# A change to a kernel

A Trainium2 kernel in raw Bass. Each change is traced through the code before it is run; then its result is given, and at the end why.

## The inputs

The reference program's inputs, by name, type and shape:

~~~text
x: float32 [4, 1024, 1024]
fside_BxSxS_0: float32 [4, 1024, 1024]
cond_512: float32 [4, 256]
L0_cond_w: float32 [1024]
L0_cond_u: float32 [1024]
L0_ffn_workspace: float32 [16, 1024]
L0_ffn_compete_w: float32 [16, 1024]
L0_ffn_compete_b: float32 [16]
L0_ffn_write_w: float32 [1024, 1024]
L0_ffn_write_b: float32 [1024]
L0_ffn_in_proj_w: float32 [3072, 1024]
L0_ffn_in_proj_b: float32 [3072]
L0_ffn_out_proj_w: float32 [1024, 1024]
L0_ffn_out_proj_b: float32 [1024]
L0_ffn_ig_w: float32 [1, 1024]
L0_ffn_ig_b: float32 [1]
L0_ffn_norm_pre_w: float32 [1024]
L0_ffn_norm_post_w: float32 [1024]
~~~

## The kernel

This version passes the check below. Parts that the changes do not touch are left out, as marked.

~~~python
import concourse.bass as bass
from concourse import mybir
from contextlib import ExitStack
fp32 = mybir.dt.float32
bf16 = mybir.dt.bfloat16
ALU = mybir.AluOpType
ACT = mybir.ActivationFunctionType
AXX = mybir.AxisListType.X
AXXY = mybir.AxisListType.XY
P = 128
B, T, C = 4, 1024, 1024
TD = 256
S, K = 16, 4
H = C // 64
NC = C // P
NT = B * NC
BS = B * S
HS = H * S
HP = H // 2
Q = 4
TQ = T // Q
# ... lines 22 to 26 left out
def wait(eng, sem, count):
    if not (isinstance(count, int) and count <= 0):
        eng.wait_ge(sem, count)
def exists(n):
    return not isinstance(n, int) or 0 <= n < NT
def over_tiles(eng, body, lag):
# ... lines 33 to 35 left out
    with eng.Fori(fill // 2, NT // 2 - 1) as j:
# ... lines 37 to 40 left out
def build(nc, xT, kT, x, cond, w_cols, u_cols, work_t, cw_cols, npre_cols, npost_cols, cb_col, wr_T, wr_b, wq, wk_T,
          wv_T, bq_cols, bk_cols, bv_cols, wo_T, wo_b, npost, out):
    with ExitStack() as ctx:
        def sb(name, shape, dt=fp32):
            return ctx.enter_context(nc.sbuf_tensor(name, shape, dt))
        def sem(name):
            return ctx.enter_context(nc.semaphore(name))
        x0T_d = nc.dram_tensor("x0T_scratch", [NT, P, T], fp32).ap()
        x1T_d = nc.dram_tensor("x1T_scratch", [NT, P, C], fp32).ap()
        A_d = nc.dram_tensor("A_scratch", [B, HP, P, NC * 32], fp32).ap()
        Bm_d = nc.dram_tensor("B_scratch", [B, 2, P, C], fp32).ap()
        sb_d = nc.dram_tensor("score_bias_scratch", [B, HP, 32], fp32).ap()
        xn_d = [nc.dram_tensor(f"x{t}_natural_scratch", [2 * B * T, C // 2], fp32).ap() for t in range(2)]
        rows_in = [[sem(f"rows_in_{t}_{k}") for k in range(K)] for t in range(2)]
        xn_out = [[sem("x0_natural_out")], [sem("x1_natural_out_even"), sem("x1_natural_out_odd")]]
# ... lines 56 to 70 left out
        bqc = sb("bqc", [P, HP])
        bkc = sb("bkc", [P, HP])
        bvc = sb("bvc", [P, HP])
# ... lines 74 to 78 left out
        lgT = sb("lgT", [P, T])
        rstd = sb("rstd", [P, TQ])
        hstat = sb("hstat", [P, 4])
        work = sb("work", [P, 18944])
        def cut(at, n):
            return work[:, at:at + n]
        banks = [ctx.enter_context(nc.psum_tensor(f"bank{i}", [P, 2 * 512], fp32)) for i in range(4)]
        decay = sb("decay", [P, NT])
        decay2 = banks[3][:, 512:512 + NT]
        cin = sem("const_in")
        c_id = sem("const_ident")
        c_dve = sem("const_dve")
        c_act = sem("const_act")
        condb = cut(16384, B * TD)
        cwraw = cut(18432, NC * S)
        cond_sems = []
        cond_ctx = ExitStack()
        def csem(name):
            cond_sems.append(cond_ctx.enter_context(nc.semaphore(name)))
            return cond_sems[-1]
        k_in = [csem("k_in_even"), csem("k_in_odd")]
        r_in = [csem(f"r_in_{i}") for i in range(3)]
        kbuf = [cut(1024 * i, T) for i in (0, 1)]
        rbuf = [cut(1024 * i, T) for i in (2, 3, 15)]
        def constants_sp(sp):
# ... lines 104 to 109 left out
            sp.dma_start(rbuf[0], xT[0, :, :]).then_inc(r_in[0], 16)
            sp.dma_start(kbuf[1], kT[1, :, :]).then_inc(k_in[1], 16)
            for n in (1, 2):
                sp.dma_start(rbuf[n], xT[n, :, :]).then_inc(r_in[n], 16)
# ... lines 114 to 170 left out
        ek = [cut(1024 * i, T) for i in (4, 5)]
        eu = [cut(1024 * i, T) for i in (6, 7)]
        late = [xres[:, n, :, :].rearrange("p a c -> p (a c)") for n in (NT - 2, NT - 1)]
        ekv, euv = cut(8192, T), [late[0], cut(9216, T)]
        gfk, gfv = cut(10240, T), [cut(11264, T), late[1]]
        den = [cut(1024 * i, T) for i in (12, 13)]
        x0T = cut(14336, T)
        diag = [cut(18432 + P * i, P) for i in (0, 1)]
        lgacc = cut(17408, B * TQ).rearrange("p (b t) -> p b t", b=B)
        ps_num, ps_den, ps_nat = banks[0], banks[1], banks[2]
        ps_lg, ps_ss = banks[3][:, 0:TQ], banks[3][:, TQ:2 * TQ]
        head_sems, tail_sems = {}, {}
        def stage_sem(held, name):
# ... lines 184 to 196 stand in the diff
        prek_ok, prev_ok, gfk_ok, gfv_ok = csem("prek_ok"), csem("prev_ok"), csem("gfk_ok"), csem("gfv_ok")
        sumk_ok, den_ok, guard_ok, l2_ok = csem("sumk_ok"), csem("den_ok"), csem("guard_ok"), csem("l2_ok")
        s_ok, y_ok, euv_used, num_ok = csem("s_ok"), csem("y_ok"), csem("euv_used"), csem("num_ok")
        x0_ok, sq_ok, nat_ok, nat_ev = csem("x0_ok"), csem("sq_ok"), csem("nat_ok"), csem("nat_ev")
        lg_ok, lg_ev = csem("lg_ok"), csem("lg_ev")
        rln_ok, rstd_ok = csem("rln_ok"), csem("rstd_ok")
        with nc.Block() as block:
            @block.sync
            def _(sp):
# ... lines 206 to 212 left out
                for n in range(NT):
# ... lines 214 to 222 left out
                    if n > 0 and n + 2 < NT:
                        wait(sp, s_ok, n)
                        sp.dma_start(rbuf[(n + 2) % 3], xT[n + 2, :, :]).then_inc(r_in[(n + 2) % 3], 16)
                    if n > 1:
                        store_natural(n - 2)
                    if n > 0:
                        wait(sp, x0_ok, n)
                        sp.dma_start(x0T_d[n - 1, :, :], x0T).then_inc(x0_out, 16)
# ... lines 231 to 237 left out
                wait(sp, euv_ok, NT)
                first_piece(sp, 0, 1)
                wait(sp, prek_ok, 2 * NT)
                first_piece(sp, 1, 1)
                wait(sp, den_ok, NT)
                first_piece(sp, 1, 3)
                store_natural(NT - 2)
                wait(sp, s_ok, NT)
                first_piece(sp, 0, 3)
# ... lines 247 to 253 stand in the diff
                constants_act(act)
                for i in range(NT + 3):
                    if i < NT:
                        wait(act, k_in[i % 2], (i // 2 + 1) * 16)
                        wait(act, euv_ok, i - 1)
                        wait(act, den_ok, i - 1)
                        nc.scalar.activation(eu[i % 2], kbuf[i % 2], ACT.Exp, bias=ucol[:, i:i + 1])\
                            .then_inc(eu_ok, 1)
                        r = rbuf[i % 3]
# ... lines 263 to 305 left out
            def _(dve):
                constants_dve(dve)
                def half(dst, src, d, done, x, y):
                    nc.vector.scalar_tensor_tensor(dst[:, x], src[:, y], d, src[:, x], ALU.mult, ALU.add)\
                        .then_inc(done, 1)
                def forward(v, d2, done):
                    nc.vector.tensor_tensor_scan(v[:, od], d2, v[:, od], 0.0, ALU.mult, ALU.add).then_inc(done, 1)
                def backward(v, d2, done):
                    back = v[:, ev][:, ::-1]
                    nc.vector.tensor_tensor_scan(back, d2, back, 0.0, ALU.mult, ALU.add).then_inc(done, 1)
# ... lines 316 to 324 left out
                for n in range(NT + 1):
# ... lines 326 to 346 left out
                    if n > 0:
                        wait(dve, y_ok, n)
                        wait(dve, num_ok, n)
                        wait(dve, x0_out, (n - 1) * 16)
# ... lines 351 to 366 left out
            def _(pool):
# ... lines 368 to 389 left out
            def _(pe):
                pe.wait_ge(c_id, 8)
                def add(ps, w, v, at, start):
                    n = v.shape[-1]
                    return nc.tensor.matmul(ps[:, at:at + n], w, v, start=start, stop=not start,
                                            skip_group_check=True)
                for n in range(NT + 1):
# ... lines 397 to 412 left out
                    if n > 0:
                        wait(pe, x0_ok, n)
                        wait(pe, nat_ev, n - 1)
                        for tc in range(NC):
                            last = nc.tensor.transpose(ps_nat[:, tc * P:(tc + 1) * P], x0T[:, tc * P:(tc + 1) * P],
                                                       ident[:])
                        last.then_inc(nat_ok, 1)
# ... lines 420 to 424 left out
                    if n > 0:
# ... lines 426 to 429 left out
                        for ps, w, v in ((ps_lg, cwz[:, c, :], x0T), (ps_ss, sumsq_w[:], den[1 - p])):
                            for q in range(Q):
                                last = nc.tensor.matmul(ps[32 * q:32 * q + 32, :], w, v[:, q * TQ:(q + 1) * TQ],
                                                        start=(c == 0 and ps is ps_lg), stop=(c == NC - 1),
                                                        skip_group_check=True)
                        last.then_inc(lg_ok, 1)
        CH = C // 2
        rowsG = [cut(8192 + CH * k, CH) for k in range(K)]
        Xb = cut(16384, CH)
        XbT = cut(14336, NC * BS).rearrange("p (c s) -> p c s", c=NC)
        wbb, tsum = cut(14848, CH), cut(15360, CH)
# ... lines 441 to 453 stand in the diff
        lognat.append(sb("lognat7", [P, P])[:].rearrange("p (b h s) -> p b h s", b=B, h=2))
        ws, npb = cut(16896, CH), cut(17920, C)
        brows = cut(17408, CH)
        obias = lgT
        def load_bias(sp, t, b):
            wait(sp, bias_in[t], 16 * b)
            sp.dma_start(sbias[:, b % 2, :], sb_d[b:b + 1, :, :].rearrange("o h r -> o (h r)").broadcast_to([P, HS]))\
                .then_inc(bias_in[t], 16)
        xTb = [cut(at, 1024).rearrange("p (c t) -> p c t", c=NC) for at in (3072, 2048)]
        xT_in = [[sem(f"xT_in_{t}_even"), sem(f"xT_in_{t}_odd")] for t in range(2)]
        def load_x(sp, t, b, tc, m, p):
            if t == 0:
                src = x0T_d[b * NC:(b + 1) * NC, :, bass.ds(tc * P, P)].rearrange("c p t -> p c t")
            else:
                src = x1T_d[m, :, :].rearrange("p (c t) -> p c t", c=NC)
            sp.dma_start(xTb[p], src).then_inc(xT_in[t][p], 16)
        b_out = [{g: sem(f"B_out_{t}_{g[0]}_{g[1]}") for g in stageB} for t in range(2)]
        def head(t):
# ... lines 472 to 479 stand in the diff
            xbt_ps, xbt_ok, wr_ps, t1_ok, t2_ok = (hsem(x) for x in ("XbT_ps", "XbT", "write_ps", "t1", "t2"))
            ssq_ok, ln_ok, rs_ok, ws_ok, wst_ps = (hsem(x) for x in ("ssq", "ln", "rstd", "ws", "wsT_ps"))
            wsT_ok, kk_ps, kz, kk_ok, vv_ps, vv_ok = (hsem(x) for x in ("wsT", "kk_ps", "kkz0", "kk", "vv_ps", "vv"))
            ss_ps, kn_ok, vn_ok, kt_ps, vt_ps = (hsem(x) for x in ("ssq_ps", "kk_nat", "vv_nat", "kkT_ps", "vvT_ps"))
            prod_ps, ev_a, ev_d, sb_ps, sb_ok = (hsem(x) for x in ("prod_ps", "ev_act", "ev_dve", "sb_ps", "sb"))
            grp_ps, grp_d, grp_a, ob_zero, ob_in = (hsem(x) for x in ("B_ps", "B_dve", "B_act", "bias_zero", "bias_in"))
# ... lines 486 to 491 stand in the diff
                if i >= 0:
                    eng.wait_ge(ev_d if i % 2 else ev_a, 2 * (i // 2 + 1))
            def group_bank(g):
                return banks[1 + g % 3]
            def wait_group(eng, g):
                if g >= 4:
                    eng.wait_ge(grp_a, g - 3)
                elif g >= 0:
                    eng.wait_ge(grp_d, g + 1)
            def keep_warm(ps, n):
                for _ in range(n):
                    nc.tensor.matmul(ps[:, 0:512], ident[:], xres[:, 0, 0:4, :], start=True, stop=True)
# ... lines 504 to 511 stand in the diff
                    sp.wait_ge(g_in[K - 1], 16)
                    for h in range(2):
                        half = slice(CH * h, CH * h + CH)
                        sp.dma_start(wbb[64 * h:64 * h + 64, :], wr_b[half].rearrange("(o c) -> o c", o=1)
                                     .broadcast_to([BS, CH])).then_inc(c_in, 16)
                        if t == 0:
                            sp.dma_start(ws[64 * h:64 * h + 64, :], work_t[:, half]).then_inc(c_in, 16)
                    if t == 0:
# ... lines 520 to 530 stand in the diff
                                     brows[::32, P * g:P * g + P].rearrange("j (b s) -> j b s", b=B))\
                            .then_inc(st_s, 16)
# ... lines 533 to 539 stand in the diff
                        if b >= 2:
                            wait_group(sp, g)
                            sp.dma_start(Bm_d[b, k, :, :], stageB[k, b]).then_inc(b_out[t][k, b], 16)
# ... lines 543 to 551 stand in the diff
                        for q in range(Q):
                            for b in range(B):
                                last = nc.tensor.matmul(psB[32 * b:32 * b + 32, q * TQ:(q + 1) * TQ],
                                                        dup[:, q, :, :], lgacc[:, b, :], start=True, stop=True,
                                                        skip_group_check=True)
                        last.then_inc(lgt_ps, 1)
                    keep_warm(psX, 8)
                    for k in range(1, K):
                        pe.wait_ge(xb_ok, k)
                        keep_warm(psX, 2 if k == 1 else 1)
                    pe.wait_ge(xb_ok, K)
                    for j in range(4):
# ... lines 564 to 584 stand in the diff
                    pe.wait_ge(ssq_ok, 1)
                    for h in range(2):
                        for k in range(2):
                            last = nc.tensor.matmul(psT[64 * h:64 * h + 64, 0:1], ident[:, 64 * k:64 * k + 64],
                                                    hstat[:, 0:1], start=(k == 0), stop=(k == 1),
# ... lines 590 to 601 stand in the diff
                    pe.wait_ge(kk_ok, 4)
                    for hp in range(HP):
                        r0 = 32 * (hp % 4)
                        last = nc.tensor.matmul(psK[r0:r0 + 1, hp // 4 * P:(hp // 4 + 1) * P], bqc[:, hp:hp + 1],
                                                kkz[:, hp, :, :], start=True, stop=True, skip_group_check=True)
                    last.then_inc(sb_ps, 1)
                    pe.wait_ge(vn_ok, 1)
                    unfold(psW, nat[1], vt_ps)
# ... lines 610 to 617 stand in the diff
                                                    start=True, stop=True)
# ... lines 619 to 629 stand in the diff
                            for j in range(4):
                                last = nc.tensor.matmul(group_bank(g)[32 * j:32 * j + 32, cols],
                                                        vvz[:, 4 * k + j, b, :], ring[k][:, j, cols],
# ... lines 633 to 647 stand in the diff
                    eng.wait_ge(grp_ps, g + 1)
# ... lines 649 to 658 stand in the diff
                @block.gpsimd
                def _(pool):
                    for s in cond_sems if t == 0 else tail_sems.values():
                        pool.sem_clear(s)
# ... lines 663 to 668 stand in the diff
                            .then_inc(g_in[k], 16)
                    nc.gpsimd.memset(obias[:], 0.0).then_inc(ob_zero, 1)
                @block.scalar
                def _(act):
                    nc.scalar.preload_act_table_set("natural_log_exp_and_others")
                    act.wait_ge(sel_ok, 2)
                    nc.scalar.activation(top8[:, 8:12], top8[:, 8:12], ACT.Exp, bias=top8[:, 12:13],
                                         accum_out=top8[:, 13:14]).then_inc(e4_ok, 1)
                    act.wait_ge(t2_ok, 1)
                    nc.scalar.activation(nat[0], tsum, ACT.Square, accum_out=hstat[:, 0:1]).then_inc(ssq_ok, 1)
                    act.wait_ge(ss_ps, 1)
                    nc.scalar.activation(hstat[:, 1:2], psT[:, 0:1], ACT.Ln, bias=tiny[:, 2:3], scale=1.0 / C)\
# ... lines 681 to 696 stand in the diff
                def _(dve):
                    logit = psB[:, :] if t == 0 else lgT[:]
                    if t == 0:
                        dve.wait_ge(lgt_ps, 1)
                    nc.vector.max(top8[:, 0:8], logit).then_inc(dtop, 1)
                    dve.wait_ge(dtop, 1)
                    nc.vector.max_index(idx8[:], top8[:, 0:8], logit).then_inc(dtop, 1)
                    dve.wait_ge(dtop, 2)
                    nc.vector.tensor_scalar(gidx[:], idx8[:, 0:K], 2.0, base[:, 0:1], ALU.mult, ALU.add)\
# ... lines 706 to 720 left out
                        nc.vector.scalar_tensor_tensor(Xb, rowsG[k], top8[:, 8 + k:9 + k], Xb, ALU.mult, ALU.add)\
                            .then_inc(xb_ok, 1)
                    dve.wait_ge(xbt_ps, 1)
                    for h in range(2):
                        nc.vector.tensor_copy(
                            XbT[:, 4 * h:4 * h + 4, :].rearrange("p j (b s) -> p j b s", b=B),
                            psA[:, 0:512].rearrange("p (j b h s) -> p j b h s", j=4, b=B, h=2)[:, :, :, h, :])\
                            .then_inc(xbt_ok, 1)
                    dve.wait_ge(xb_ok, K)
# ... lines 730 to 736 stand in the diff
                    nc.vector.tensor_tensor(wsT.rearrange("p (h j) x -> p j h x", h=2),
                                            psC.rearrange("p (j h x) -> p j h x", j=4, h=2),
                                            npostc[:].rearrange("p (h j o) -> p j h o", h=2, o=1)
                                            .broadcast_to([P, 4, 2, BS]), ALU.mult).then_inc(wsT_ok, 1)
                    dve.wait_ge(rs_ok, 1)
                    if t == 0:
                        dve.wait_ge(np_in, 16)
                    for h in range(2):
                        rows = slice(64 * h, 64 * h + 64)
# ... lines 746 to 749 left out
                    for ps, z, bias, have, done in ((psT, kkz, bkc, kt_ps, kk_ok), (psW, vvz, bvc, vt_ps, vv_ok)):
                        dve.wait_ge(have, 1)
                        for h in range(2):
                            for e in range(2):
                                rows = slice(64 * e, 64 * e + 64)
                                nc.vector.tensor_tensor(
                                    z[rows, 4 * h:4 * h + 4, :, S * e:S * e + S],
                                    ps[rows, :].rearrange("p (j g b s) -> p j g b s", j=4, g=2, b=B)[:, :, h, :, :],
                                    bias[rows, 4 * h:4 * h + 4].rearrange("p (h o i) -> p h o i", o=1, i=1)
                                    .broadcast_to([64, 4, B, S]), ALU.add).then_inc(done, 1)
                        if z is kkz:
                            dve.wait_ge(sb_ps, 1)
                            nc.vector.tensor_copy(brows[:, 0:2 * P], psK[:, 0:2 * P]).then_inc(sb_ok, 1)
                    for i in range(1, HP, 2):
                        copy_product(dve, nc.vector.tensor_copy, i)
                    dve.wait_ge(ob_in, 16)
                    for g in range(4):
                        nc.vector.tensor_tensor(group_home(dve, g), group_bank(g)[:, :], obias[:], ALU.add)\
                            .then_inc(grp_d, 1)
        x1s = [cut(4096 + 1024 * i, 1024) for i in (0, 1)]
        y = cut(6144, C)
        sc = [cut(7168 + 256 * i, 256) for i in (0, 1)]
        att, attT = cut(7680, 256), cut(7936, 256)
        x1T, lp = cut(8192, C), cut(9216, P)
        xo = [cut(8192, C), cut(9216, C)]
        junks = [cut(9344, 512).bitcast(bf16), cut(16384, 512).bitcast(bf16)]
        stat = sb("stat", [P, 8])
        mx, den16 = sb("mx", [P, H]), sb("den16", [P, H])
        def tail(t):
            first = t == 0
            junk = junks[t]
            def tsem(name):
                return stage_sem(tail_sems, f"tail_{name}")
            x1_out, xo_in = (
                [tsem(f"{v}_even"), tsem(f"{v}_odd")] for v in ("x1_out", "xo_in"))
            sc_ps, mx_ok, sub_ok, e_ok, sum_ok, rc_ok, att_ok = (
                tsem(v) for v in ("scores_ps", "max", "sub", "exp", "sum", "rcp", "att"))
            bias_ok, mat_in = tsem("bias"), tsem("matrices_in")
            at_ps, at_ev, o_ps, y_ok, ssq_ok, ln_ok, rs_ok, x1_ok = (
# ... lines 789 to 796 stand in the diff
                fin = tsem("final")
            def wait_Bm(eng):
                for g in b_out[t]:
                    eng.wait_ge(b_out[t][g], 16)
            ps_s = [banks[0][:, 0:256], banks[0][:, 512:768]]
            ps_at, ps_l = banks[1][:, 0:256], banks[1][:, 512:640]
            ps_l2, ps_lt = banks[1][:, 640:672], banks[1][:, 768:768 + P]
            ps_o, ps_x = banks[2], banks[3]
            rcp, mxp = (den16[:], mx[:]) if first else (banks[3][:, 512:528], banks[3][:, 528:544])
            def turned(m):
                return m - (NT - NC) + 1
            def tiles(eng, body, lag):
# ... lines 809 to 811 left out
                else:
                    over_tiles(eng, body, lag)
            with nc.Block() as block:
                @block.sync
                def _(sp):
                    def store(m, p):
                        if first:
                            wait(sp, x1_ok, m + 1)
                            sp.dma_start(xn_d[1].rearrange("(m p h) c -> m p (h c)", m=NT, h=2)[m, :, :], x1s[p])\
                                .then_inc(xn_out[1][p], 16)
                            wait(sp, xt_ev, m + 1)
                            sp.dma_start(x1T_d[m, :, :], x1T).then_inc(x1T_out, 16)
                        else:
                            wait(sp, fin, m + 1)
                            sp.dma_start(out[m, :, :], x1s[p]).then_inc(x1_out[p], 16)
                    def load_residual(m, p):
                        if not first:
# ... lines 829 to 842 stand in the diff
                                step(b, tc, b * NC + tc, tc % 2)
                        else:
                            with sp.Fori(0, 2) as j:
                                for p in range(2):
                                    step(b, j * 2 + p, j * 2 + (b * NC + p), p)
                        for tc in range(4, NC):
                            if 2 <= b + 1 < B:
                                i, part = (b + 1) % 2, tc % 2
                                if tc == 4:
                                    wait(sp, o_ps, NC * b)
                                    wait(sp, mat_in, 64 * (b - 1))
                                if tc < 6:
                                    sp.dma_start(Amat[:, i, 4 * part:4 * part + 4, :],
# ... lines 856 to 868 left out
                    for m in range(NT - 4, NT):
                        if first and m == NT - 2:
                            wait(sp, sc_ps, NT)
                            for slot in (2, 0):
                                for a in (2, 3):
                                    first_piece(sp, slot, a)
# ... lines 875 to 877 left out
                            first_piece(sp, 1, 3)
                        store(m, m % 2)
                        if m + 2 < NT:
                            load_residual(m + 2, m % 2)
                    if first:
                        first_piece(sp, 1, 2)
                        for p in range(2):
                            wait(sp, xt_ps, NT - 1 + p)
                            wait(sp, saved, NT - 1 + p)
# ... lines 887 to 893 stand in the diff
                @block.tensor
                def _(pe):
                    def scores(m, p, part):
                        i = m // NC % 2
                        if part == 0:
                            wait(pe, bias_in[t], (m // NC + 1) * 16)
                            wait(pe, xT_in[t][p], (m // 2 + 1) * 16)
                            wait(pe, bias_ok, m - 1)
                        for c in range(4 * part, 4 * part + 4):
                            last = nc.tensor.matmul(ps_s[p], xTb[p][:, c, :], Amat[:, i, :, c * 32:c * 32 + 32],
                                                    start=(c == 0), stop=(c == NC - 1))
                        if part == 1:
                            last.then_inc(sc_ps, 1)
                    def body(m, p):
                        if exists(m + 1):
                            scores(m + 1, 1 - p, 0)
                        if exists(m):
                            wait(pe, att_ok, m + 1)
                            wait(pe, at_ev, m)
                            for k in range(2):
                                last = nc.tensor.transpose(ps_at[:, k * P:(k + 1) * P], att[:, k * P:(k + 1) * P],
                                                           ident[:])
                            last.then_inc(at_ps, 1)
                        if first and exists(m - 3) and turned(m - 3) > 0:
                            wait(pe, l_ok, m - 2)
# ... lines 919 to 921 left out
                        if exists(m + 1):
                            scores(m + 1, 1 - p, 1)
                        if exists(m):
# ... lines 925 to 927 left out
                            for k in range(2):
                                for h in range(2):
                                    cols = slice(512 * h, 512 * h + 512)
                                    last = nc.tensor.matmul(ps_o[:, cols], attT[:, k * P:(k + 1) * P],
                                                            Bmat[k][:, i, cols], start=(k == 0), stop=(k == 1),
                                                            skip_group_check=True)
                            last.then_inc(o_ps, 1)
                        if first and exists(m - 2):
                            wait(pe, xt_ev, m - 1)
                            wait(pe, l_ok, m - 2)
                            wait(pe, lt_ev, turned(m - 3))
                            for c in range(NC):
                                q = c % Q
                                last = nc.tensor.matmul(ps_l[32 * q:32 * q + 32, :], cwz[:, c, :],
                                                        x1T[:, c * P:(c + 1) * P], start=(c < Q), stop=(c >= Q),
                                                        skip_group_check=True)
                            last.then_inc(l_ps, 1)
                        if first and exists(m - 1):
                            wait(pe, x1_ok, m)
                            for c in range(NC):
                                last = nc.tensor.transpose(ps_x[:, c * P:(c + 1) * P],
                                                           x1s[1 - p][:, c * P:(c + 1) * P], ident[:])
                            last.then_inc(xt_ps, 1)
# ... lines 951 to 958 stand in the diff
                    def submax(m, p):
                        s3 = sc[p].rearrange("p (h s) -> p h s", h=H)
                        wait(dve, sc_ps, m + 1)
                        wait(dve, bias_in[t], (m // NC + 1) * 16)
                        nc.vector.tensor_tensor(sc[p], ps_s[p], sbias[:, m // NC % 2, :], ALU.add)\
                            .then_inc(bias_ok, 1)
                        wait(dve, bias_ok, m + 1)
                        nc.vector.tensor_reduce(mxp, s3, AXX, ALU.max).then_inc(mx_ok, 1)
                        wait(dve, mx_ok, m + 1)
# ... lines 968 to 970 left out
                    def body(m, p):
# ... lines 972 to 982 left out
                        if first and exists(m - 3):
                            n = m - 3
                            wait(dve, l2_ps, m - 2)
                            wait(dve, rs2_ok, m - 2)
                            nc.vector.tensor_scalar(lognat[n % NC][:, n // NC, :, :],
                                                    ps_l2.rearrange("p (h s) -> p h s", h=2),
                                                    stat2[1 - p][:, 2:3], None, ALU.mult).then_inc(l_ok, 1)
# ... lines 990 to 999 left out
                        if exists(m - 1):
# ... lines 1001 to 1003 left out
                            else:
                                wait(dve, xn_out[1][1 - p], (m - 1) // 2 * 16)
                                wait(dve, saved, m - 2)
                                wait(dve, xt_ps, m - 2)
                                wait(dve, ssq2_ok, m - 2)
# ... lines 1009 to 1013 left out
                def _(act):
# ... lines 1015 to 1018 left out
                    def body(m, p):
# ... lines 1020 to 1023 left out
                        if first and exists(m - 3) and turned(m - 3) > 0:
                            tc = (m - 3) % NC
                            wait(act, lt_ps, turned(m - 3))
                            nc.scalar.activation(lgT[:, tc * P:(tc + 1) * P], ps_lt, ACT.Copy)\
# ... lines 1028 to 1038 left out
                        if first and exists(m - 2):
                            wait(act, l_ps, m - 1)
                            nc.scalar.activation(lp, ps_l, ACT.Copy).then_inc(lp_ok, 1)
                        if first and exists(m - 1):
                            q = stat2[1 - p]
                            wait(act, x1_ok, m)
                            wait(act, l_ok, m - 2)
                            nc.scalar.activation(junk, x1s[1 - p], ACT.Square, accum_out=q[:, 0:1])\
                                .then_inc(ssq2_ok, 1)
                            wait(act, ssq2_ok, m)
                            nc.scalar.activation(q[:, 1:2], q[:, 0:1], ACT.Ln, bias=tiny[:, 2:3],
                                                 scale=1.0 / C).then_inc(ln2_ok, 1)
                            wait(act, ln2_ok, m)
                            nc.scalar.activation(q[:, 2:3], q[:, 1:2], ACT.Exp, scale=-0.5).then_inc(rs2_ok, 1)
                            wait(act, xt_ps, m)
                            wait(act, l_ps, m - 1)
                            wait(act, x1T_out, (m - 1) * 16)
                            nc.scalar.activation(x1T, ps_x[:, :], ACT.Copy).then_inc(xt_ev, 1)
# ... lines 1057 to 1060 left out
                if first:
                    @block.gpsimd
                    def _(pool):
                        for s in head_sems.values():
# ... lines 1065 to 1070 left out
                else:
                    @block.gpsimd
                    def _(pool):
# ... lines 1074 to 1084 left out
def kernel(**inputs):
# ... lines 1086 to 1093 left out
    order = np.concatenate([np.arange(0, T, 2), np.arange(1, T, 2)])
    x, k = i["x"][:, order, :], i["fside_BxSxS_0"][:, order, :]
    ipw, ipb = i["L0_ffn_in_proj_w"], i["L0_ffn_in_proj_b"]
    arrays = {
        "xT": x.transpose(0, 2, 1).reshape(NT, P, T),
# ... lines 1099 to 1110 left out
        "wq": chunked(ipw[:C]),
        "wk_T": chunked(ipw[C:2 * C].T),
        "wv_T": chunked(ipw[2 * C:].T),
# ... lines 1114 to 1116 left out
        "wo_T": chunked(i["L0_ffn_out_proj_w"].T),
# ... lines 1118 to 1130 left out
~~~

## The check

Each version is built for the chip and then run in the instruction-level simulator with its race detector on. The run must end, and the outputs must be finite and agree with the reference within bounds. A version can fail by a data race, a semaphore race, a deadlock, NaN or inf, wrong values, a read of memory that it has not written, or a refusal by the build. The simulator fills memory that was never written with NaN and refuses most reads of bytes that still belong to an earlier tile. The race detector takes semaphore waits and drains, with what follows from them, as order. Queue order serves between TensorE's matmuls and transposes, except in the row-tile case below; on another engine it does not order a compute instruction's write after an earlier compute instruction's read, whatever the distance. It also counts as data races, when nothing orders them, two engines on one PSUM bank and 32-partition quadrant, reads included; two matmuls from different row tiles of one tiling mode into one bank and quadrant; and two Pool instructions in which different Q7 cores both read or both write the same 16 partitions, the cores being counted from each operand's start partition. A wait on an engine's compute instruction covers its earlier compute instructions. Most reads of SBUF or PSUM bytes last written under another tensor's name are refused, padding included.

## Change 1, to the kernel above

~~~diff
--- before.py
+++ after.py
@@ -184,13 +184,12 @@
             if name not in held:
                 held[name] = sem(name)
             return held[name]
-        w_in = [stage_sem(head_sems, f"head_weights_in_{i}") for i in range(3)]
-        first_in = [stage_sem(head_sems, f"head_first_weights_in_{i}") for i in range(3)]
+        w_in = [[stage_sem(head_sems, f"head_weights_in_{i}_{a}") for a in range(4)] for i in range(3)]
         ring = [cut(at, 4096).rearrange("p (a c) -> p a c", a=4) for at in (0, 4096, 10240)]
         def first_piece(sp, slot, a):
             w, i = ((wr_T, 0), (wr_T, 1), (wk_T, 0))[slot]
-            sp.dma_start(ring[slot][:, a, :], w[:, 4 * i + a, :]).then_inc(first_in[slot], 16)
-        x0_out = csem("x0_out")
+            sp.dma_start(ring[slot][:, a, :], w[:, 4 * i + a, :]).then_inc(w_in[slot][a], 16)
+        x0_out = sem("x0_out")
         kc_ok, ek_ok, eu_ok = csem("kc_ok"), csem("ek_ok"), csem("eu_ok")
         er_raw, er_ok, l1_ok = csem("er_raw"), csem("er_ok"), csem("l1_ok")
         dg_ok, ekv_ok, euv_ok = csem("diag_ok"), csem("ekv_ok"), csem("euv_ok")
@@ -247,7 +246,6 @@
                 wait(sp, x0_ok, NT)
                 sp.dma_start(x0T_d[NT - 1, :, :], x0T).then_inc(x0_out, 16)
                 store_natural(NT - 1)
-                sp.wait_ge(x0_out, 16 * NT)
             @block.scalar
             def _(act):
                 nc.scalar.preload_act_table_set("natural_log_exp_and_others")
@@ -441,13 +439,15 @@
         nat = [cut(14336, CH), cut(14848, CH)]
         kkz = cut(8192, 1024).rearrange("p (h b s) -> p h b s", h=HP, b=B)
         vvz = cut(9216, 1024).rearrange("p (h b s) -> p h b s", h=HP, b=B)
-        stageA = [cut(14336 + 512 * i, 512) for i in range(4)]
-        stageB = {(0, 2): cut(8192, 1024), (0, 3): cut(8192, 1024), (1, 2): cut(2048, 1024), (1, 3): cut(8192, 1024)}
+        stageA = [cut(14336 + 512 * i, 512) for i in range(5)]
+        NA = len(stageA)
+        stageB = {(0, 2): cut(8192, 1024), (0, 3): cut(8192, 1024), (1, 2): lgT[:], (1, 3): cut(8192, 1024)}
         groups = [(0, 2), (0, 0), (0, 1), (0, 3), (1, 2), (1, 3), (1, 0), (1, 1)]
         Amat = cut(10240, 4096).rearrange("p (i h x) -> p i h x", i=2, h=HP)
         Bmat = [cut(at, 2048).rearrange("p (i x) -> p i x", i=2) for at in (14336, 0)]
         sbias = sb("sbias", [P, 2, HS])
         bias_in = [sem("score_bias_in_0"), sem("score_bias_in_1")]
+        x1T_out = sem("x1T_out")
         wsT = cut(16384, NC * BS).rearrange("p (c x) -> p c x", c=NC)
         lognat = [cut(at, P).rearrange("p (b h s) -> p b h s", b=B, h=2)
                   for at in (16384, 16512, 16640, 16768, 9856, 9984, 10112)]
@@ -472,8 +472,9 @@
             def hsem(name):
                 return stage_sem(head_sems, f"head_{name}")
             c_in, np_in, st_s = hsem("constants_in"), hsem("npost_in"), hsem("bias_out")
-            wo_in = [hsem(f"wo_in_{i}") for i in range(4)]
-            st_a = [hsem(f"A_out_{i}") for i in range(4)]
+            wo_in = [hsem(f"wo_in_{i}") for i in range(HP)]
+            st_a = [hsem(f"A_out_{i}") for i in range(NA)]
+            sc_ps = stage_sem(tail_sems, "tail_scores_ps")
             lgt_ps, lgT_ok, dtop, sel_ok, idx_ok = (hsem(x) for x in ("lgt_ps", "lgT", "top", "sel", "index"))
             g_in = rows_in[t]
             e4_ok, w4_ok, xb_ok = (hsem(x) for x in ("e4", "w4", "Xb"))
@@ -486,6 +487,8 @@
             psA, psB, psX, ps3 = banks[0], banks[1], banks[3], banks[2]
             psC, psK = ps3[:, 0:512], ps3[:, 512:1024]
             psW, psT = psB[:, 0:512], psB[:, 512:1024]
+            stream = ((0, wk_T, 1, wr_ps, 0, 2), (1, wv_T, 0, wr_ps, 1, 2), (2, wv_T, 1, kk_ps, 0, 2),
+                      (0, wq, 0, kk_ps, 1, 3), (1, wq, 1, vv_ps, 0, 3))
             def prod(i):
                 return banks[(0, 3)[i % 2]]
             def wait_product(eng, i):
@@ -504,8 +507,6 @@
             with nc.Block() as block:
                 @block.sync
                 def _(sp):
-                    def piece(slot, w, i):
-                        sp.dma_start(ring[slot], w[:, 4 * i:4 * i + 4, :]).then_inc(w_in[slot], 16)
                     if t == 0:
                         for a in range(4):
                             first_piece(sp, 2, a)
@@ -520,11 +521,12 @@
                         sp.dma_start(npb, npost.rearrange("(o c) -> o c", o=1).broadcast_to([P, C])).then_inc(np_in, 16)
                     sp.wait_ge(ob_zero, 1)
                     sp.dma_start(obias[0:S, :], wo_b.rearrange("(o c) -> o c", o=1).broadcast_to([S, C])).then_inc(ob_in, 16)
-                    for slot, w, i, free, count in ((0, wk_T, 1, wr_ps, 1),
-                                                    (1, wv_T, 0, wr_ps, 2), (2, wv_T, 1, kk_ps, 1),
-                                                    (0, wq, 0, kk_ps, 2), (1, wq, 1, vv_ps, 1)):
-                        sp.wait_ge(free, count)
-                        piece(slot, w, i)
+                    for n, (slot, w, i, free, used, load) in enumerate(stream):
+                        for a in range(4):
+                            sp.wait_ge(free, 4 * used + a + 1)
+                            if n > 0:
+                                sp.wait_ge(w_in[stream[n - 1][0]][a], 16 * stream[n - 1][5])
+                            sp.dma_start(ring[slot][:, a, :], w[:, 4 * i + a, :]).then_inc(w_in[slot][a], 16)
                     sp.wait_ge(sb_ok, 1)
                     for g in range(2):
                         sp.dma_start(sb_d[:, 4 * g:4 * g + 4, :].rearrange("b j s -> j b s"),
@@ -533,7 +535,7 @@
                     for i in range(HP):
                         wait_product(sp, i)
                         sp.dma_start(A_d[2:B, i, :, :].rearrange("b p x -> p b x"),
-                                     stageA[i % 4].rearrange("p (b x) -> p b x", b=2)).then_inc(st_a[i % 4], 16)
+                                     stageA[i % NA].rearrange("p (b x) -> p b x", b=2)).then_inc(st_a[i % NA], 16)
                     sp.wait_ge(st_s, 32)
                     load_bias(sp, t, 0)
                     for g, (k, b) in enumerate(groups):
@@ -543,9 +545,11 @@
                         if g == 3:
                             load_bias(sp, t, 1)
                             sp.wait_ge(grp_ps, 4)
-                            load_x(sp, t, 0, 0, 0, 0)
-                    for i in range(4):
-                        sp.wait_ge(st_a[i], 16 * 2)
+                            sp.wait_ge(x0_out if t == 0 else x1T_out, 16 * NT)
+                            for m in range(2):
+                                load_x(sp, t, 0, m, m, m)
+                    for i in range(NA):
+                        sp.wait_ge(st_a[i], 16 * ((HP - 1 - i) // NA + 1))
                 @block.tensor
                 def _(pe):
                     if t == 0:
@@ -564,21 +568,21 @@
                         last = nc.tensor.transpose(psA[:, j * P:(j + 1) * P], Xb[:, j * P:(j + 1) * P], ident[:])
                     last.then_inc(xbt_ps, 1)
                     pe.wait_ge(xbt_ok, 2)
-                    def project(ps, xT, i, slot, done):
+                    def project(ps, xT, i, slot, load, done):
                         for c in range(4 * i, 4 * i + 4):
+                            pe.wait_ge(w_in[slot][c % 4], 16 * load)
                             for q in range(Q):
                                 last = nc.tensor.matmul(
                                     ps[32 * q:32 * q + 32, :], xT[:, c, 32 * (q % 2):32 * (q % 2) + 32],
                                     ring[slot][:, c % 4, CH * (q // 2):CH * (q // 2) + CH],
                                     start=(c == 0), stop=(c == NC - 1), skip_group_check=True)
-                        last.then_inc(done, 1)
+                            last.then_inc(done, 1)
                     def unfold(ps, src, done):
                         for j in range(4):
                             last = nc.tensor.transpose(ps[:, j * P:(j + 1) * P], src[:, j * P:(j + 1) * P], ident[:])
                         last.then_inc(done, 1)
                     for i in range(2):
-                        pe.wait_ge(first_in[i], 16 * 4)
-                        project(psW, XbT, i, i, wr_ps)
+                        project(psW, XbT, i, i, 1, wr_ps)
                     keep_warm(psX, 1)
                     pe.wait_ge(t2_ok, 1)
                     unfold(psC, tsum, wst_ps)
@@ -590,12 +594,10 @@
                                                     skip_group_check=True)
                     last.then_inc(ss_ps, 1)
                     pe.wait_ge(wsT_ok, 1)
-                    for i, slot, done, count in ((0, 2, first_in, 4), (1, 0, w_in, 1)):
-                        pe.wait_ge(done[slot], 16 * count)
-                        project(psK, wsT, i, slot, kk_ps)
+                    for i, slot, load in ((0, 2, 1), (1, 0, 2)):
+                        project(psK, wsT, i, slot, load, kk_ps)
                     for i, slot in ((0, 1), (1, 2)):
-                        pe.wait_ge(w_in[slot], 16)
-                        project(psC, wsT, i, slot, vv_ps)
+                        project(psC, wsT, i, slot, 2, vv_ps)
                         if i == 0:
                             pe.wait_ge(kn_ok, 1)
                             unfold(psT, nat[0], kt_ps)
@@ -610,8 +612,7 @@
                     for hp in range(HP):
                         ps = prod(hp)
                         wait_product(pe, hp - 2)
-                        if hp % 4 == 0:
-                            pe.wait_ge(w_in[hp // 4], 16 * 2)
+                        pe.wait_ge(w_in[hp // 4][hp % 4], 16 * 3)
                         for c in range(NC):
                             last = nc.tensor.matmul(ps[:, c * P:(c + 1) * P],
                                                     ring[hp // 4][:, hp % 4, c * P:(c + 1) * P], kkz[:, hp, :, :],
@@ -619,11 +620,12 @@
                         last.then_inc(prod_ps, 1)
                     pe.wait_ge(vv_ok, 4)
                     pe.wait_ge(sb_ok, 1)
-                    wait_product(pe, HP - 1)
                     for g, (k, b) in enumerate(groups):
                         if g % 4 == 0:
-                            for i in range(2):
-                                pe.wait_ge(wo_in[2 * k + i], 16)
+                            for j in range(4):
+                                pe.wait_ge(wo_in[4 * k + j], 16)
+                        if g == 2:
+                            wait_product(pe, HP - 1)
                         wait_group(pe, g - 3)
                         for h in range(2):
                             cols = slice(CH * h, CH * h + CH)
@@ -633,15 +635,21 @@
                                                         start=True, stop=True, skip_group_check=True)
                         last.then_inc(grp_ps, 1)
                     wait_product(pe, HP - 2)
-                    keep_warm(banks[0], 3)
+                    wait_product(pe, HP - 1)
+                    pe.wait_ge(bias_in[t], 16)
+                    pe.wait_ge(xT_in[t][0], 16)
+                    for c in range(NC):
+                        last = nc.tensor.matmul(banks[0][:, 0:HS], xTb[0][:, c, :], Amat[:, 0, :, c * 32:c * 32 + 32],
+                                                start=(c == 0), stop=(c == NC - 1))
+                    last.then_inc(sc_ps, 1)
                 def copy_product(eng, copy, i):
                     eng.wait_ge(prod_ps, i + 1)
                     done, ps = ev_d if i % 2 else ev_a, prod(i)
                     new = ps[:, :].rearrange("p (c b r) -> p b c r", c=NC, b=B)
                     copy(Amat[:, :, i, :].rearrange("p b (c r) -> p b c r", c=NC), new[:, 0:2, :, :])\
                         .then_inc(done, 1)
-                    wait(eng, st_a[i % 4], 16 * (i // 4))
-                    copy(stageA[i % 4].rearrange("p (b c r) -> p b c r", b=2, c=NC), new[:, 2:B, :, :])\
+                    wait(eng, st_a[i % NA], 16 * (i // NA))
+                    copy(stageA[i % NA].rearrange("p (b c r) -> p b c r", b=2, c=NC), new[:, 2:B, :, :])\
                         .then_inc(done, 1)
                 def group_home(eng, g):
                     k, b = groups[g]
@@ -649,10 +657,12 @@
                     if b < 2:
                         if k == 0:
                             for j in (2 * b, 2 * b + 1):
-                                eng.wait_ge(st_a[j], 16 * 2)
+                                eng.wait_ge(st_a[j], 16 * ((HP - 1 - j) // NA + 1))
                         return Bmat[k][:, b, :]
                     if (k, b) == (0, 3):
                         eng.wait_ge(b_out[t][0, 2], 16)
+                    if (k, b) == (1, 2):
+                        eng.wait_ge(grp_d, 4)
                     if (k, b) == (1, 3):
                         eng.wait_ge(b_out[t][0, 3], 16)
                     return stageB[k, b]
@@ -663,6 +673,8 @@
                     pool.wait_ge(idx_ok, 1)
                     for done in xn_out[t]:
                         pool.wait_ge(done, 16 * NT // len(xn_out[t]))
+                    if t == 1:
+                        pool.wait_ge(x1T_out, 16 * NT)
                     for k in range(K):
                         pool.indirect_dma_start(out=rowsG[k], out_offset=None, in_=xn_d[t],
                                                 in_offset=bass.IndirectOffsetOnAxis(ap=gidx[:, k:k + 1], axis=0))\
@@ -681,16 +693,16 @@
                         .then_inc(ln_ok, 1)
                     act.wait_ge(ln_ok, 1)
                     nc.scalar.activation(hstat[:, 2:3], hstat[:, 1:2], ACT.Exp, scale=-0.5).then_inc(rs_ok, 1)
-                    act.wait_ge(kk_ps, 2)
+                    act.wait_ge(kk_ps, NC)
                     act.wait_ge(rs_ok, 1)
                     nc.scalar.activation(nat[0], psK, ACT.Copy, scale=hstat[:, 2:3]).then_inc(kn_ok, 1)
-                    act.wait_ge(vv_ps, 2)
+                    act.wait_ge(vv_ps, NC)
                     nc.scalar.activation(nat[1], psC, ACT.Copy, scale=hstat[:, 2:3]).then_inc(vn_ok, 1)
                     for i in range(0, HP, 2):
                         copy_product(act, lambda o, x: nc.scalar.activation(o, x, ACT.Copy), i)
-                        act.wait_ge(prod_ps, i + 2)
-                        act.dma_start(ring[i // 4][:, i % 4:i % 4 + 2, :], wo_T[:, i:i + 2, :])\
-                            .then_inc(wo_in[i // 2], 16)
+                        for j in (i, i + 1):
+                            act.wait_ge(prod_ps, j + 1)
+                            act.dma_start(ring[j // 4][:, j % 4, :], wo_T[:, j, :]).then_inc(wo_in[j], 16)
                     for g in range(4, 8):
                         nc.scalar.activation(group_home(act, g), group_bank(g)[:, :], ACT.Copy).then_inc(grp_a, 1)
                 @block.vector
@@ -730,7 +742,7 @@
                     nc.vector.memset(cut(8192, 2048), 0.0).then_inc(kz, 1)
                     dve.wait_ge(c_in, 16 * (4 if t == 0 else 2))
                     nc.vector.tensor_tensor(wbb, wbb, ws, ALU.add).then_inc(t1_ok, 1)
-                    dve.wait_ge(wr_ps, 2)
+                    dve.wait_ge(wr_ps, NC)
                     dve.wait_ge(t1_ok, 1)
                     nc.vector.tensor_tensor(tsum, psW, wbb, ALU.add).then_inc(t2_ok, 1)
                     dve.wait_ge(wst_ps, 1)
@@ -789,8 +801,8 @@
                 tsem(v) for v in ("attT_ps", "attT", "out_ps", "y", "ssq", "ln", "rstd", "x1"))
             saved = tsem("x1_saved")
             if first:
-                x1T_out, xt_ps, xt_ev, ssq2_ok, ln2_ok, rs2_ok, l_ps, lp_ok, l2_ps, l_ok = (
-                    tsem(v) for v in ("x1T_out", "x1T_ps", "x1T", "ssq2", "ln2", "rstd2", "l_ps", "lp",
+                xt_ps, xt_ev, ssq2_ok, ln2_ok, rs2_ok, l_ps, lp_ok, l2_ps, l_ok = (
+                    tsem(v) for v in ("x1T_ps", "x1T", "ssq2", "ln2", "rstd2", "l_ps", "lp",
                                       "l2_ps", "logits"))
                 lt_ps, lt_ev = tsem("lt_ps"), tsem("lt")
             else:
@@ -829,14 +841,15 @@
                             wait(sp, fin, m - 1)
                             sp.dma_start(xo[p], x[m, :, :]).then_inc(xo_in[p], 16)
                     def step(b, tc, m, p):
-                        if not (isinstance(m, int) and m == 0):
+                        if not (isinstance(m, int) and m < 2):
                             wait(sp, sc_ps, m - 1)
                             load_x(sp, t, b, tc, m, p)
+                        if isinstance(m, int) and m == 2:
+                            wait_Bm(sp)
                         if exists(m - 4):
                             store(m - 4, p)
                         if exists(m - 2):
                             load_residual(m - 2, p)
-                    wait_Bm(sp)
                     for b in range(B):
                         if b == 0 or first:
                             for tc in range(4):
@@ -887,7 +900,6 @@
                             wait(sp, ssq2_ok, NT - 1 + p)
                             sp.wait_ge(xn_out[1][p], 16 * NT // 2)
                             first_piece(sp, 1, p)
-                        sp.wait_ge(x1T_out, 16 * NT)
                     else:
                         for p in range(2):
                             sp.wait_ge(x1_out[p], 16 * NT // 2)
@@ -951,8 +963,6 @@
                         if first and exists(m - 2):
                             wait(pe, lp_ok, m - 1)
                             nc.tensor.matmul(ps_l2, lp, fold[:].rearrange("p h s -> p (h s)"), start=True, stop=True).then_inc(l2_ps, 1)
-                    scores(0, 0, 0)
-                    scores(0, 0, 1)
                     tiles(pe, body, 3 if first else 0)
                 @block.vector
                 def _(dve):
~~~

### Trace

1. The hunks, in order.
   - Hunk 1: `first_in` is merged into per-piece `w_in[slot][a]`, and `x0_out` changes from `csem` to `sem`.
   - Hunk 2: the sync stream's closing `sp.wait_ge(x0_out, 16 * NT)` is removed.
   - Hunk 3: `stageA` grows to 5 slots, `stageB[(1, 2)]` moves to `lgT`, and `x1T_out` becomes long-lived.
   - Head hunks: weights stream by quarter. `wo_in` has 8 semaphores. Two `load_x` calls and the first score run in the head. The `wait_product(pe, HP - 1)` moves to `g == 2`.
   - Pool hunk: for `t == 1` it waits `x1T_out`.
   - Scalar and vector hunks: counts become `NC`.
   - Tail hunks: `sc_ps` is shared. `step` skips m = 0 and 1. `wait_Bm(sp)` moves to m = 2. The closing `x1T_out` wait and `scores(0, ...)` are removed.

2. Do the weight counts agree? `project` increments `done` once per c, so `wr_ps`, `kk_ps` and `vv_ps` each reach 8. The first stream entry (0, wk_T, 1, wr_ps, 0, 2) waits `wr_ps` at 1..4, which are the four chunks read from slot 0. Entry 2 waits 5..8 (slot 1). Entry 3 waits `kk_ps` 1..4 (slot 2). Entry 4 waits `kk_ps` 5..8 (slot 0, load 2). Entry 5 waits `vv_ps` 1..4 (slot 1, load 2). Loads per slot are 3, 3 and 2. The products wait `16 * 3` on slots 0 and 1, and each reload follows a read that followed the previous load. The counts close.

3. Do the staging slots collide? `stageA[4]` is work 16384..16896, which is also `wsT`. It is written for product 4 only after `prod_ps` >= 5, and TensorE's projections reading `wsT` precede that product in its queue. With HP = 8 and NA = 5, slots 0..2 are used twice and slots 3, 4 once: `(7 - i) // 5 + 1` gives 2, 2, 2, 1, 1. `group_home` for b = 0 covers slots 0, 1 (14336..15360), and for b = 1 slots 2, 3. This is consistent.

4. Is `lgT` free for `stageB[(1, 2)]`? `obias = lgT` is read by VectorE for g = 0..3, and group 4 on ScalarE waits `grp_d` 4. In tail 0, ScalarE writes `lgT` only from `turned(m - 3) > 0`, i.e. m - 3 >= 24. By then the sync stream's `wait_Bm` at m = 2 precedes the loads that feed those tiles. That access is ordered.

5. The early score: `load_x` writes 3072..4096 and 2048..3072, the tail of ring slot 0, after `grp_ps` 4, so the four k = 0 groups have read it. `x0_out` at 512 (or `x1T_out`) covers the DRAM read. Bank 0 holds even products, and `wait_product(pe, HP - 2)` waits `ev_a` 8, which is all of them. The odd copies into `Amat` are covered by `wait_product(pe, HP - 1)`. At g = 2 the bank is 3, which odd products used, so the moved wait is in time.

6. Does the clear of `tail_sems` in head 1 race with the new `sc_ps` increment? The pool clears, then gathers. The gathers lead through `xb_ok` to the matmul that increments `sc_ps`. The chain orders them. In the tail, `scores(m + 1)` continues from count 1, so `sc_ps` stays m + 1.

7. The removed `sp.wait_ge(x0_out, 16 * NT)`. NT = 4 * 8 = 32. The last store reads `x0T`, `cut(14336, T)`, bytes of columns 14336..15360, and is issued as the 32nd `x0_out` increment. VectorE's own wait is `(n - 1) * 16`, at most 31 * 16, so nothing in the first block waits the 32nd on the printed lines.

8. Who next writes those columns in head 0? `wbb` is `cut(14848, CH)`, columns 14848..15360, fully inside `x0T`. The sync queue writes it with a DMA after only `sp.wait_ge(g_in[K - 1], 16)`. VectorE writes `XbT`, 14336..14848, after `xbt_ps`. The new `x0_out` wait stands much later, before `load_x` at g == 3.

9. Does the gather imply the store finished? The pool waits `idx_ok` and `xn_out[0]` at 16 * 32, so every natural-layout store is done, including `store_natural(NT - 1)`, issued after the `x0T` store. But that is another DMA's semaphore. The Trainium skill on DMA says completion is not FIFO per issuing engine, and a later DMA's full count says nothing about an earlier one's other engines. So neither issue order nor `xn_out` orders the last `x0T` read before the `wbb` write. The body of `store_natural` is left out and is not guessed at. For `x1T` the change does add `pool.wait_ge(x1T_out, 16 * NT)` before the gathers, but head 0 has no counterpart.

10. The moved `wait_Bm`. The head's sync stream ends on `st_a` only, so the `b_out` DMA of group (1, 3), reading columns 8192..9216, may be in flight when tail 0 starts. Tail 0's ScalarE writes `x1T = cut(8192, C)` for tile 0 in body m = 1, after `x1_ok` 1, `xt_ps` 1, and `l_ps` and `x1T_out` counts of 0.

11. Does anything on that path pass through `wait_Bm`? TensorE's body 1 first runs `scores(2, ...)`, which needs the load for m = 2. In `step`, `load_x` for m = 2 is issued after `sc_ps` 1 and before `if isinstance(m, int) and m == 2: wait_Bm(sp)`. Tiles 0 and 1 were loaded in the head. So on the printed lines the first `x1T` write needs no increment that follows `wait_Bm`. Before the change `wait_Bm` came ahead of the m = 1 load, which body 0 needs. A wait by another engine may stand in left-out lines, but none is printed. The t = 1 tail is unlike this, since its residual load into 8192 follows `wait_Bm`.

12. Weighing. Counts, shapes and slot arithmetic hold, and no circular wait appears. Two accesses lost their order: the last `x0T` store against `wbb` and `XbT` in head 0, and the (1, 3) `stageB` store against the first `x1T` write in tail 0. The first is met earlier and needs no particular schedule to be unordered. The forecast is a data race, on columns 14848..15360 first. The remaining doubt is in the left-out lines.

Verdict before the run: it fails with a data race (chance of passing: 23 in 100).

### Result

The version passed the check. It also gave the right result on a Trainium2 chip.

## Why change 1 passed

A near version failed with a data race:

~~~text
RaceCondition: Single-core race (core 0)
WRITE(work) without proper synchronization with prior op READ(work) that updates x1T_out to 512, but this WRITE only waited on x1T_out >= 496. Both are SDMA packets (numbered per (queue, engine) ring, over the whole run, in the order their producers registered them): prior is packets on HWDGE queue of SP (qSPDynamicHW) engines 0,1,2,3,4,5,6,7,8,9,10,11,12,13,14,15 (#306 on engine 0); current is packets on SWDGE queue 0 (qPoolDynamic) engines 0,1,2,3,4,5,6,7,8,9,10,11,12,13,14,15 (#4 on engine 0): different DMA queues, and nothing but a waited semaphore orders packets across queues. Remedy: wai [cut]
[cut]
~~~

From that version to this one:

~~~diff
--- before.py
+++ after.py
@@ -674,4 +674,6 @@
                     for done in xn_out[t]:
                         pool.wait_ge(done, 16 * NT // len(xn_out[t]))
+                    if t == 1:
+                        pool.wait_ge(x1T_out, 16 * NT)
                     for k in range(K):
                         pool.indirect_dma_start(out=rowsG[k], out_offset=None, in_=xn_d[t],
~~~

The passing version rests on what protects `work` once the closing waits on `x0_out` and `x1T_out` are gone.

For x1T the guard is the new `if t == 1:` with `pool.wait_ge(x1T_out, 16 * NT)`. The near version lacked only that. Its message names a write on the Pool queue that had waited `x1T_out` to 496, against a read that raises it to 512. That is likely a gather into `rowsG`, which starts at column 8192, where `x1T` also starts. In `store`, the `x1T_d` DMA follows the `xn_d[1]` DMA, so waiting `xn_out[1]` cannot cover it. The likely source of 496 is ScalarE's `wait(act, x1T_out, (m - 1) * 16)` at m = 32.

For x0T the order is reversed: the store raising `x0_out` is followed on the same queue by `store_natural(NT - 1)`. The Trainium skill on DMA says that on one engine's queue a completed later descriptor means the earlier one has finished reading. The pool waits `xn_out[0]`, gathers, and `g_in[K - 1]` admits `wbb`. This needs the natural store to use all engines the x0T store used, which its unprinted body leaves likely rather than shown. Removing the x0T order is not run.

The trace in hindsight. Step 9 went wrong: "neither issue order nor `xn_out` orders the last `x0T` read before the `wbb` write". It used the warning about DMAs on different numbers of engines and assumed it also settled a read. The same skill page guarantees finished reading, not finished writing, behind a later completed descriptor on one engine's queue. The printed `store_natural(NT - 1)` after the x0T store, set against `store` with x1T last, shows why only x1T got a pool wait.

Step 11 repeats the error: "the first `x1T` write needs no increment that follows `wait_Bm`" is true of the sync stream's `wait_Bm` but insufficient. The m = 2 load follows the (1, 3) `stageB` store on the sync queue. Both have 128 partitions outermost, hence 16 engines by that page's rule. `scores(2, ...)` waits `xT_in[0][0]` at 32 before the transposes that raise `xt_ps`, which ScalarE awaits. So the second fault is absent too, and step 12's "Two accesses lost their order" falls with both.

To carry over. When a wait on a DMA store is removed, check whether the store only reads the reused SBUF bytes and whether a waited, later DMA on the same queue covers all its engines. If no later DMA on the sync queue is waited before another queue or engine reuses the bytes, as with x1T here, where only the `first_piece` loads follow and they are not waited before the gathers, the store needs its own wait.
